# Tidying of the attention stage's vector-side maximum helpers and of names and one PSUM tensor's shape in the middle stage

A Trainium2 kernel in raw Bass, reviewed for correctness before it was run.

## The reference

~~~python
import numpy as np
import jax
import jax.numpy as jnp
def _softmax(x, axis=-1):
    return jax.nn.softmax(x, axis=axis)
def _gelu(x):
    return jax.nn.gelu(x, approximate=True)
def _silu(x):
    return jax.nn.silu(x)
def _sigmoid(x):
    return jax.nn.sigmoid(x)
def _layernorm(x, axis=-1, eps=1e-05):
    m = jnp.mean(x, axis=axis, keepdims=True)
    v = jnp.var(x, axis=axis, keepdims=True)
    return (x - m) / jnp.sqrt(v + eps)
def _scatter_add(tgt, idx, src, axis=0):
    return tgt.at[idx].add(src)
def _segment_sum(src, seg, n):
    return jax.ops.segment_sum(src, seg, n)
kernel_name = 'mk_adaln_d1_jaxref_r4_e1a56e'
def setup_inputs(seed: int=0):
    np.random.seed(seed)
    _w = jnp.asarray
    def _L0_attn_setup():
        import jax, jax.numpy as jnp
        import numpy as np
        MAX_WAVELENGTH = 10000.0
        NEG_INF = -1000000000.0
        def apply_rope(x):
            S, D = (x.shape[1], x.shape[-1])
            inv_freq = 1.0 / MAX_WAVELENGTH ** (jnp.arange(0, D, 2, dtype=jnp.float32) / D)
            t = jnp.arange(S, dtype=jnp.float32)[:, None] * inv_freq[None, :]
            emb = jnp.concatenate([t, t], axis=-1)
            cos = jnp.cos(emb)[None, :, None, :].astype(x.dtype)
            sin = jnp.sin(emb)[None, :, None, :].astype(x.dtype)
            x1, x2 = jnp.split(x, 2, axis=-1)
            rotated = jnp.concatenate([-x2, x1], axis=-1)
            return x * cos + rotated * sin
        key = jax.random.key(seed)
        k1, k2, k3 = jax.random.split(key, 3)
        B, S, dim = (2, 512, 256)
        x = jax.random.normal(k1, (B, S, dim), dtype=jnp.float32)
        w_qkv = jax.random.normal(k2, (dim, 3 * dim), dtype=jnp.float32) * dim ** (-0.5)
        w_proj = jax.random.normal(k3, (dim, dim), dtype=jnp.float32) * dim ** (-0.5)
        b_proj = jnp.zeros((dim,), dtype=jnp.float32)
        return {'x': x, 'w_qkv': w_qkv, 'w_proj': w_proj, 'b_proj': b_proj}
    _L0_attn_in = _L0_attn_setup()
    def _L0_ffn_setup():
        import jax, jax.numpy as jnp
        import numpy as np
        B, S, D = (1, 512, 256)
        E, K, F = (8, 2, 352)
        NS = 2
        SCALE = 2.5
        def _swiglu_mlp(x, wg, wu, wd):
            return jax.nn.silu(x @ wg) * (x @ wu) @ wd
        key = jax.random.key(seed)
        ks = jax.random.split(key, 8)
        s = 0.02
        return {'hidden_states': jax.random.normal(ks[0], (B, S, D), jnp.float32), 'gate_w': jax.random.normal(ks[1], (E, D), jnp.float32) * s, 'w_gate': jax.random.normal(ks[2], (E, D, F), jnp.float32) * s, 'w_up': jax.random.normal(ks[3], (E, D, F), jnp.float32) * s, 'w_down': jax.random.normal(ks[4], (E, F, D), jnp.float32) * s, 'sw_gate': jax.random.normal(ks[5], (D, F * NS), jnp.float32) * s, 'sw_up': jax.random.normal(ks[6], (D, F * NS), jnp.float32) * s, 'sw_down': jax.random.normal(ks[7], (F * NS, D), jnp.float32) * s}
    _L0_ffn_in = _L0_ffn_setup()
    _L0_c = _w((lambda *s: np.random.randn(*s).astype(np.float32) * 0.05)(4, 256))
    _L0_wmod = _w((lambda *s: np.random.randn(*s).astype(np.float32) * 0.05)(256, 6 * 256) * 256 ** (-0.5))
    _d = {'L0_attn_x': _L0_attn_in['x'], 'L0_attn_w_qkv': _L0_attn_in['w_qkv'], 'L0_attn_w_proj': _L0_attn_in['w_proj'], 'L0_attn_b_proj': _L0_attn_in['b_proj'], 'L0_ffn_gate_w': _L0_ffn_in['gate_w'], 'L0_ffn_w_gate': _L0_ffn_in['w_gate'], 'L0_ffn_w_up': _L0_ffn_in['w_up'], 'L0_ffn_w_down': _L0_ffn_in['w_down'], 'L0_ffn_sw_gate': _L0_ffn_in['sw_gate'], 'L0_ffn_sw_up': _L0_ffn_in['sw_up'], 'L0_ffn_sw_down': _L0_ffn_in['sw_down'], 'L0_c': _L0_c, 'L0_wmod': _L0_wmod}
    _x0 = _d['L0_attn_x']
    _d['L0_attn_x'] = jax.random.normal(jax.random.fold_in(jax.random.key(seed), 1), (4, 2048, 256), dtype=_x0.dtype)
    del _x0
    return _d
def reference(L0_attn_x, L0_attn_w_qkv, L0_attn_w_proj, L0_attn_b_proj, L0_ffn_gate_w, L0_ffn_w_gate, L0_ffn_w_up, L0_ffn_w_down, L0_ffn_sw_gate, L0_ffn_sw_up, L0_ffn_sw_down, L0_c, L0_wmod):
    def _L0_attn_ref(x, w_qkv, w_proj, b_proj):
        import jax, jax.numpy as jnp
        import numpy as np
        MAX_WAVELENGTH = 10000.0
        NEG_INF = -1000000000.0
        def apply_rope(x):
            S, D = (x.shape[1], x.shape[-1])
            inv_freq = 1.0 / MAX_WAVELENGTH ** (jnp.arange(0, D, 2, dtype=jnp.float32) / D)
            t = jnp.arange(S, dtype=jnp.float32)[:, None] * inv_freq[None, :]
            emb = jnp.concatenate([t, t], axis=-1)
            cos = jnp.cos(emb)[None, :, None, :].astype(x.dtype)
            sin = jnp.sin(emb)[None, :, None, :].astype(x.dtype)
            x1, x2 = jnp.split(x, 2, axis=-1)
            rotated = jnp.concatenate([-x2, x1], axis=-1)
            return x * cos + rotated * sin
        B, S, dim = x.shape
        heads = 16
        head_dim = dim // heads
        scale = head_dim ** (-0.5)
        qkv = x @ w_qkv
        qkv = qkv.reshape(B, S, 3, heads, head_dim)
        Q, K, V = (qkv[:, :, 0], qkv[:, :, 1], qkv[:, :, 2])
        Q = apply_rope(Q)
        K = apply_rope(K)
        attn = jnp.einsum('bqhd,bkhd->bhqk', Q, K) * scale
        causal = jnp.tril(jnp.ones((S, S), dtype=bool))[None, None]
        attn = jnp.where(causal, attn, jnp.asarray(NEG_INF, attn.dtype))
        attn = jax.nn.softmax(attn, axis=-1)
        out = jnp.einsum('bhqk,bkhd->bqhd', attn, V).reshape(B, S, dim)
        return out @ w_proj + b_proj
    def _L0_ffn_ref(hidden_states, gate_w, w_gate, w_up, w_down, sw_gate, sw_up, sw_down):
        import jax, jax.numpy as jnp
        import numpy as np
        B, S, D = (1, 512, 256)
        E, K, F = (8, 2, 352)
        NS = 2
        SCALE = 2.5
        def _swiglu_mlp(x, wg, wu, wd):
            return jax.nn.silu(x @ wg) * (x @ wu) @ wd
        identity = hidden_states
        x = hidden_states.reshape(-1, hidden_states.shape[-1])
        T = x.shape[0]
        logits = x.astype(jnp.float32) @ gate_w.astype(jnp.float32).T
        scores = jax.nn.softmax(logits, axis=-1)
        topk_w, topk_i = jax.lax.top_k(scores, K)
        topk_w = topk_w / (topk_w.sum(-1, keepdims=True) + 1e-20) * SCALE
        combine = jnp.zeros((T, E), jnp.float32).at[jnp.arange(T)[:, None], topk_i].set(topk_w)
        g = jax.nn.silu(jnp.einsum('td,edf->etf', x, w_gate)) * jnp.einsum('td,edf->etf', x, w_up)
        expert_out = jnp.einsum('etf,efd->etd', g, w_down)
        y = jnp.einsum('te,etd->td', combine, expert_out).astype(x.dtype)
        y = y.reshape(identity.shape)
        return y + _swiglu_mlp(identity, sw_gate, sw_up, sw_down)
    x = L0_attn_x
    mod = (_silu(L0_c) @ L0_wmod).reshape(L0_c.shape[0], 6, 1, -1)
    sa, ca, ga, sb, cb, gb = (mod[:, 0], mod[:, 1], mod[:, 2], mod[:, 3], mod[:, 4], mod[:, 5])
    ga = (2 * (ga >= 0) - 1) * jnp.maximum(jnp.abs(ga), 0.25)
    gb = (2 * (gb >= 0) - 1) * jnp.maximum(jnp.abs(gb), 0.25)
    h = _layernorm(x, axis=-1) * (1 + ca) + sa
    x = x + ga * _L0_attn_ref(h, L0_attn_w_qkv, L0_attn_w_proj, L0_attn_b_proj)
    h = _layernorm(x, axis=-1) * (1 + cb) + sb
    x = x + gb * _L0_ffn_ref(h, L0_ffn_gate_w, L0_ffn_w_gate, L0_ffn_w_up, L0_ffn_w_down, L0_ffn_sw_gate, L0_ffn_sw_up, L0_ffn_sw_down)
    return x
_drawn_inputs = setup_inputs
def setup_inputs(seed=0):
    import zlib
    import numpy as np
    out = dict(_drawn_inputs(seed))
    spreads = {'L0_attn_b_proj': (0.0, 0.303)}
    factors = {'L0_ffn_gate_w': 7.358,
     'L0_ffn_w_gate': 6.468,
     'L0_ffn_w_up': 6.415,
     'L0_ffn_w_down': 6.399,
     'L0_ffn_sw_gate': 8.0,
     'L0_ffn_sw_up': 8.0,
     'L0_ffn_sw_down': 8.0}
    for name, (base, spread) in spreads.items():
        noise = np.random.default_rng([zlib.crc32(name.encode()), seed]).standard_normal(out[name].shape)
        drawn = base * np.exp(spread * noise) if base else spread * noise
        out[name] = jnp.asarray(drawn.astype(out[name].dtype))
    for name, factor in factors.items():
        out[name] = (out[name] * factor).astype(out[name].dtype)
    return out
~~~

## The kernel before

This version passed the check below.

Parts that the change does not touch are left out, as marked.

~~~python
from contextlib import ExitStack
import numpy as np
import concourse.bass as bass
from concourse import mybir
F32 = mybir.dt.float32
BF16 = mybir.dt.bfloat16
F32R = mybir.dt.float32r
U32 = mybir.dt.uint32
ALU = mybir.AluOpType
ACT = mybir.ActivationFunctionType
AX = mybir.AxisListType
ds = bass.ds
P = 128
B, S, D = 4, 2048, 256
DC = D // P
H, HD = 16, 16
HALF = HD // 2
ST = 512
TPS = ST // P
SPB = S // ST
NT = S // P
HG = 4
GROUPS = B * H // HG
GPB = H // HG
VW = 32
ROWS = 96
QPART = (0, 0, 0, 1, 1, 2)
KPART = (0, 1, 2, 0, 1, 0)
PARTS = ("high", "low")
PRODUCTS = ((0, 0), (0, 1), (1, 0))
E, F, FS = 8, 352, 704
EPS = 1e-5
SCALE = HD ** -0.5
ROUTE_SCALE = 2.5
NEG = -1e30
LOWEST = -3e38
GATE_MIN = 0.25
SA, CA, GA, SB_, CB, GB = range(6)
MOD_CHUNKS = [v * DC + c for v in (SA, CA) for c in range(DC)]
M_SA, M_CA = 0, DC
TOPK = 2
NST = B * SPB
REGION = B * S + ST
NB = (TOPK * B * S + E * (ST - 1)) // ST
MOST = B * S // ST
# ... lines 46 to 52 left out
def block_kernel(nc, x, w_qkv, w_proj, b_proj, gate_w, w_gate, w_up, w_down, sw_gate, sw_up, sw_down,
# ... lines 54 to 62 left out
    iota_dram = nc.inline_tensor(np.tile(number, (P, TPS, 1)), "expert_number").ap()
    steps_dram = nc.inline_tensor(np.tile(np.arange(MOST, dtype=np.float32) * ST, (P, E, 1)), "plan_steps").ap()
    plan_dram = nc.inline_tensor(np.tile(np.stack([block_no + 0 * number, number * REGION + block_no * ST,
                                                   number + 0 * block_no]), (P, 1, 1, 1)), "plan_tables").ap()
    qk_dram = nc.dram_tensor("qk_parts", (GROUPS, 2, 3, HG * HD, S), BF16, kind="Internal").ap()
    v_dram = nc.dram_tensor("v_ones", (GROUPS * S, HG * VW), F32, kind="Internal").ap()
    o_dram = nc.dram_tensor("attn_out", (GROUPS * S, HG * HD), F32, kind="Internal").ap()
    x1_dram = nc.dram_tensor("x_mid", (B * S, D), F32, kind="Internal").ap()
    h2_dram = nc.dram_tensor("h2_t", (B * SPB * P, DC * ST), F32, kind="Internal").ap()
    rows_dram = nc.dram_tensor("expert_rows", (E * REGION, D), F32, kind="Internal").ap()
    made_dram = nc.dram_tensor("expert_made", (NB * ST, D), F32, kind="Internal").ap()
    with ExitStack() as whole:
        def keep(name, shape, dt):
            return whole.enter_context(nc.sbuf_tensor(name, shape, dt))
        C = dict(
# ... lines 78 to 98 left out
def setup_stage(nc, C, ident_dram, cond, wmod, gate_w):
    with ExitStack() as ctx:
        def sb(name, shape, dt=F32):
            return ctx.enter_context(nc.sbuf_tensor(name, shape, dt))
        def sem(name):
            return ctx.enter_context(nc.semaphore(name))
# ... lines 105 to 116 left out
        ps_t = ctx.enter_context(nc.psum_tensor("su_ps_t", [P, DC, B], F32))
        ps_gw = ctx.enter_context(nc.psum_tensor("su_ps_gw", [P, DC, E], F32))
        ps_m = ctx.enter_context(nc.psum_tensor("su_ps_m", [P, len(MOD_CHUNKS), B], F32))
        ps_g = ctx.enter_context(nc.psum_tensor("su_ps_g", [P, B, 2, D], F32))
# ... lines 121 to 140 left out
        def _(v):
# ... lines 142 to 154 left out
            v.wait_ge(products, 1)
            v.tensor_copy(mod_t[:, :, :], ps_m[:, :, :]).then_inc(dve, 1)
            v.wait_ge(dve, 5)
            m = mod_t[:, M_CA:M_CA + DC, :]
# ... lines 159 to 163 left out
            v.scalar_tensor_tensor(mag[:, :, :, :].rearrange("p b g d -> p (b g d)"),
                                   ps_g[:, :, :, :].rearrange("p b g d -> p (b g d)"), GATE_MIN,
                                   minus[:, :, :, :].rearrange("p b g d -> p (b g d)"), ALU.max, ALU.max).then_inc(dve, 1)
            v.wait_ge(dve, 8)
            for b in range(B):
# ... lines 169 to 199 left out
def qkv_stage(nc, C, x_flat, w_qkv, cos_dram, sin_dram, qk_dram, v_dram):
    QK = 2 * D
    QC = QK // P
# ... lines 203 to 218 left out
    with ExitStack() as ctx:
        def sb(name, shape, dt=F32):
            return ctx.enter_context(nc.sbuf_tensor(name, shape, dt))
        def ps(name, shape, dt=F32):
            return ctx.enter_context(nc.psum_tensor(name, shape, dt))
        def sem(name):
            return ctx.enter_context(nc.semaphore(name))
# ... lines 226 to 270 left out
        QK_DMAS, V_DMAS = 2 * QC, GPB
# ... lines 272 to 315 left out
        def _(pool):
# ... lines 317 to 334 left out
            def third(u, t, slot):
                pool.wait_ge(part2, u * TPS + (t + 1))
                pool.tensor_tensor(parts[:, slot, 2, :, t * P:(t + 1) * P], rest[:, t, :, :],
                                   parts[:, slot, 1, :, t * P:(t + 1) * P], ALU.subtract).then_inc(part3, 1)
            def run(b, s, more, tile):
                for t in range(TPS):
# ... lines 341 to 349 left out
        def _(v):
# ... lines 351 to 363 left out
            def normalise(u, slot, x_slot):
                v.wait_ge(rstd_done, u + 1)
                for t in range(TPS):
                    ins = v.tensor_scalar(xn[:, slot, t, :], x_in[:, x_slot, t, :], mv[:, t, 0:1], rstd[:, t:t + 1],
                                          ALU.subtract, ALU.mult)
                    ins.then_inc(xn_done, 1)
                v.wait_ge(xn_done, (u + 1) * TPS)
                v.sem_inc(x_read, 1)
            def rope(u, t, tile):
# ... lines 373 to 378 left out
                G = QK // HD
# ... lines 380 to 385 left out
            def leave(u, t, slot):
# ... lines 387 to 389 left out
                v.tensor_tensor(rest[:, t, :, :], ps_x[:, t % 2, :, :],
                                parts[:, slot, 0, :, t * P:(t + 1) * P], ALU.subtract).then_inc(rest_done, 1)
            def run(b, s, more, tile):
                for t in range(TPS):
# ... lines 394 to 486 left out
def attention_stage(nc, C, qk_dram, v_dram, o_dram):
    MROWS = 2
    NQ = SPB
    POSITIONS = [(qt, kc) for qt in reversed(range(NQ)) for kc in range(TPS * (qt + 1))]
    NPOS = len(POSITIONS)
    STEPS = 2 * NPOS
    LAST_OF = [u for u, (qt, kc) in enumerate(POSITIONS) if kc == TPS * (qt + 1) - 1]
    LATE = TPS * (NQ - 1)
    PIECES = [(kt, qi, h) for kt in reversed(range(NQ)) for qi in reversed(range(TPS * kt, NT)) for h in range(HG)]
    LATE_END = 1 + max(i for i, (kt, qi, h) in enumerate(PIECES) if qi >= LATE)
    LATE_LAG = 8
    ITEMS = ["turn rest"] + PIECES[:LATE_END + LATE_LAG] + ["turn late"] + PIECES[LATE_END + LATE_LAG:]
    NITEM = len(ITEMS)
    COUNT = ((HG * TPS, LATE, TPS), (HG * LATE, 0, LATE))
    PSLOTS = 4
    LOADS = 2 * len(QPART)
    MAX_DMAS = MROWS * HG
# ... lines 504 to 506 left out
    with ExitStack() as ctx:
        def sb(name, shape, dt=F32):
            return ctx.enter_context(nc.sbuf_tensor(name, shape, dt))
        def ps(name, shape, dt=F32):
            return ctx.enter_context(nc.psum_tensor(name, shape, dt))
        def sem(name):
            return ctx.enter_context(nc.semaphore(name))
# ... lines 514 to 553 left out
        def _(sp):
# ... lines 555 to 561 left out
            def load_v(g, slot):
                for r in range(NQ):
                    sp.dma_start(vs[:, slot, r * TPS:(r + 1) * TPS, :],
                                 v_dram[ds(g * S + r * ST, ST), :].rearrange("(n p) w -> p n w", p=P)) \
                        .then_inc(v_in[slot], 16)
            def store_max(gm, slot, l):
                n, q0, nq = COUNT[l]
                sp.wait_ge(max_cut, gm * 2 + (l + 1))
                for row, src in ((ROWS, top), (ROWS + 1, low)):
                    for h in range(HG):
                        sp.dma_start(q_st[row:row + 1, slot, h, q0 * P:(q0 + nq) * P],
# ... lines 573 to 607 left out
        def _(pool):
# ... lines 609 to 611 left out
            pool.wait_ge(pool_own, 2)
            pool.affine_select(out=mask_qk[:, :], in_=mask_qk[:, :], compare_op=ALU.is_ge, fill=NEG, base=0,
                               pattern=[[-1, P]], channel_multiplier=1).then_inc(init, 1)
            pool.affine_select(out=mask_kq[:, :], in_=mask_kq[:, :], compare_op=ALU.is_ge, fill=NEG, base=0,
                               pattern=[[1, P]], channel_multiplier=-1).then_inc(init, 1)
            pool.wait_ge(init, 3)
            pool.memset(k_st[ROWS:ROWS + MROWS, :, :, :].rearrange("p s h t -> p (s h t)"), 1.0).then_inc(init, 1)
        @block.scalar
        def _(act):
# ... lines 621 to 626 left out
            with act.Fori(0, GROUPS) as g:
                for u, (qt, kc) in enumerate(POSITIONS):
                    j = max(0, kc - TPS * qt)
                    for pair in range(2):
                        act.wait_ge(scored, g * STEPS + (2 * u + pair + 1))
# ... lines 632 to 634 left out
                                       ps_s[:, pair, :, j * P:ST], ACT.Exp, scale=SCALE).then_inc(exp_done, 1)
                    if u - 1 in LAST_OF:
                        copy_o(g, LAST_OF.index(u - 1))
                copy_o(g, NQ - 1)
        @block.vector
        def _(v):
            v.sem_inc(m_taken, 2)
            v.sem_inc(o_done, 1)
            v.wait_ge(init, 4)
            def piece(gm, what, count):
                kt, qi, h = what
                w = min(ST, (qi + 1) * P - kt * ST)
                dst = piece_late[:, h * TPS + qi - LATE, kt:kt + 1] if qi >= LATE else \
                    piece_rest[:, h * LATE + qi, kt:kt + 1]
                v.wait_ge(m_done, count)
                v.tensor_reduce(dst, ps_m[:, count_slot[0], 0:w], AX.X, ALU.max).then_inc(m_taken, 1)
            count_slot = [0]
            def negate(gm, l, count):
                v.wait_ge(m_taken, count + 2)
                v.tensor_reduce(nmax[l][:, :], (piece_late, piece_rest)[l][:, :, :], AX.X, ALU.max, negate=True) \
                    .then_inc(max_own, 1)
            def cut(gm, l, count, slot):
                n = COUNT[l][0]
                v.wait_ge(m_done, count)
                v.tensor_copy(top[0:n, l, :], ps_m[0:n, slot, 0:P]).then_inc(top_own, 1)
                v.wait_ge(top_own, gm * 2 + (l + 1))
                v.tensor_tensor(low[0:n, l, :], ps_m[0:n, slot, 0:P], top[0:n, l, :], ALU.subtract).then_inc(max_cut, 1)
                v.wait_ge(max_cut, gm * 2 + (l + 1))
                v.sem_inc(m_taken, 1)
            def item(gm, i, base, stored):
                count_slot[0] = (i + 1) % 2
                what = ITEMS[i]
                if what == "turn rest":
                    if stored[1]:
                        v.wait_ge(*stored[1])
                    cut(gm - 1, 1, base + i + 1, count_slot[0])
                elif what == "turn late":
                    if stored[0]:
                        v.wait_ge(*stored[0])
                    cut(gm, 0, base + i + 1, count_slot[0])
                else:
                    piece(gm, what, base + i + 1)
                    if i == LATE_END:
                        negate(gm, 0, base + i + 1)
            def divide(g, k):
                v.wait_ge(o_turned, g * NQ + (k + 1 + 2))
                flat = ps_t[:, :, :].rearrange("p t (h w) -> p (t h) w", w=VW)
                v.reciprocal(o_inv[:, k % 2, :], flat[:, :, HD]).then_inc(inv_own, 1)
                v.wait_ge(inv_own, g * NQ + (k + 1))
                v.wait_ge(o_stored[k % 2], g * (16 * NQ // 2) + 16 * (k // 2 + 1))
                v.tensor_tensor(o_out[:, k % 2, :, :], flat[:, :, 0:HD],
                                o_inv[:, k % 2, :].unsqueeze(2).to_broadcast([P, TPS * HG, HD]), ALU.mult) \
                    .then_inc(o_done, 1)
            def body(it, par, maxima):
                g = it * 2 + par
                base = g * NITEM + (NITEM - 1)
                stored = ((max_in[par][0], (it + 1) * (16 * MAX_DMAS)),
                          (max_in[1 - par][1], (it + 1) * (16 * MAX_DMAS)))
                for u in range(NPOS):
                    for i in items_at(u):
                        if maxima or i == 0:
                            item(g + 1, i, base, stored)
                    if u - 3 in LAST_OF:
                        divide(g, LAST_OF.index(u - 3))
                if maxima:
                    negate(g + 1, 1, base + NITEM)
                divide(g, NQ - 1)
            for i in range(1, NITEM):
                item(0, i, -1, (None, None))
            negate(0, 1, NITEM - 1)
            with v.Fori(0, GROUPS // 2 - 1) as it:
                body(it, 0, True)
                body(it, 1, True)
            body(GROUPS // 2 - 1, 0, True)
            body(GROUPS // 2 - 1, 1, False)
        @block.tensor
        def _(pe):
            pe.sem_inc(pv_done, PSLOTS)
            pe.sem_inc(o_turned, 2)
            pe.wait_ge(init, 4)
            def item(gm, i, base, slot, turn):
                bank = (i + 1) % 2
                what = ITEMS[i]
                pe.wait_ge(m_taken, base + i + 1)
                if isinstance(what, str):
                    l = 1 if what == "turn rest" else 0
                    pe.wait_ge(max_own, (gm - l) * 2 + (l + 1))
                    stand_alone(pe, held)
                    pe.transpose(ps_m[0:COUNT[l][0], bank, 0:P], nmax[l][:, :], ident[:, :]).then_inc(m_done, 1)
                    return
                kt, qi, h = what
                if i == 1 or ITEMS[i - 1][0] != kt:
                    pe.wait_ge(qk_in[slot][kt], turn * (16 * LOADS))
                w = min(ST, (qi + 1) * P - kt * ST)
                diag = kt == qi // TPS
                last = pe.matmul(ps_m[:, bank, 0:w], q_st[0:ROWS, slot, h, qi * P:(qi + 1) * P],
                                 k_st[0:ROWS, slot, h, kt * ST:kt * ST + w], start=True, stop=not diag)
                if diag:
                    last = pe.matmul(ps_m[:, bank, w - P:w], ident_b[:, :], mask_qk[:, :], start=False, stop=True)
                last.then_inc(m_done, 1)
            def scores(g, u, slot, pair):
                qt, kc = POSITIONS[u]
                diag = kc >= TPS * qt
                j = max(0, kc - TPS * qt)
                pe.wait_ge(exp_done, g * STEPS + (2 * u + pair + 1))
                for hh in range(2):
# ... lines 741 to 749 left out
            def values(g, u, slot, pair):
                qt, kc = POSITIONS[u]
                j = max(0, kc - TPS * qt)
                if kc == 0:
                    pe.wait_ge(o_copied, g * NQ + (NQ - 1 - qt + 1))
# ... lines 755 to 767 left out
            def body(it, par, maxima):
                g = it * 2 + par
                base = g * NITEM + (NITEM - 1)
                credits = 1 if par else 0
                for u, (qt, kc) in enumerate(POSITIONS):
# ... lines 773 to 775 left out
                    for step in range(4):
# ... lines 777 to 786 left out
                        for i in todo[len(todo) * step // 4:len(todo) * (step + 1) // 4]:
                            item(g + 1, i, base, 1 - par, it + (1 + par))
                    if u - 2 in LAST_OF:
                        turn_o(g, LAST_OF.index(u - 2))
# ... lines 791 to 801 left out
def middle_stage(nc, C, o_dram, x_flat, w_proj, b_proj, iota_dram, x1_dram, h2_dram,
                 rows_dram, steps_dram, plan_dram):
    FIRST, LAST = -4, NST
    RSLOTS = 4
# ... lines 806 to 815 left out
    with ExitStack() as ctx:
        def sb(name, shape, dt=F32):
            return ctx.enter_context(nc.sbuf_tensor(name, shape, dt))
        def ps(name, shape, dt=F32):
            return ctx.enter_context(nc.psum_tensor(name, shape, dt))
        def sem(name):
            return ctx.enter_context(nc.semaphore(name))
        ident, ga, gate_t, sb_row, cb_row = (C[k] for k in ("ident", "ga", "gate_t", "sb", "cb"))
        count, plan = C["count"], C["plan"]
        wp = sb("wp", [P, DC, D])
        bp = sb("bp", [P, D])
# ... lines 827 to 841 left out
        rows = sb("rows", [P, RSLOTS, TPS, D])
        h2 = sb("h2", [P, 2, DC, ST])
        lg = sb("lg", [P, TPS, E])
        lmax = sb("lmax", [P, TPS])
        ex = sb("ex", [P, TPS, E])
        z = sb("z", [P, TPS])
# ... lines 848 to 875 left out
        plan_f = sb("plan_f", [P, 2, NB])
        pad_f = sb("pad_f", [P, E])
        pad_at = sb("pad_at", [P, E], U32)
        mine = sb("mine", [P, NST * TOPK * TPS, E])
        made_f = sb("made_f", [P, NST * TOPK * TPS])
        zeros = sb("zeros", [P, TPS, D])
        ps_o = ps("ps_o3", [P, DC, ST])
        ps_p = ps("ps_p", [P, TPS, D])
        ps_h = ps("ps_h", [P, DC, ST])
        ps_l = ps("ps_l", [P, 1, TPS, E])
        ps_rank = ps("ps_rank", [P, TPS + 1, E])
        ps_r, ps_all = ps_rank[:, 0:TPS, :], ps_rank[:, TPS, :]
        held = sem("p3_held")
        consts = sem("p3_consts")
        in_done = [sem(f"p3_in{i}") for i in range(2)]
        o_read = sem("p3_o_read")
        xb_done = sem("p3_xb")
        ot_done = sem("p3_ot")
        ot_read = sem("p3_ot_read")
# ... lines 895 to 903 left out
        logits = sem("p3_logits")
        lmax_done = sem("p3_lmax")
        ex_done = sem("p3_ex")
        max_own = sem("p3_max")
        route = sem("p3_route")
        init = sem("p3_init")
        scale_done = sem("p3_scale")
        rows_done = sem("p3_rows")
        chosen_done = sem("p3_chosen")
        ranked = sem("p3_ranked")
        late_own = sem("p3_late_own")
        at_done = sem("p3_at")
        scattered = sem("p3_scattered")
        rows_out = sem("p3_rows_out")
        x1_stored = [sem(f"p3_x1_stored{i}") for i in range(2)]
        h2_stored = [sem(f"p3_h2_stored{i}") for i in range(2)]
        tables_in = sem("p3_tables")
        zeroed = sem("p3_zeroed")
        step_done = sem("p3_step")
        planned = sem("p3_planned")
        padded = sem("p3_padded")
        IN_DMAS = 1 + GPB
        ROUTE = 11
        LATE = 4
        block = ctx.enter_context(nc.Block())
        @block.sync
        def _(sp):
            sp.dma_start(wp[:, :, :], w_proj.rearrange("(c p) n -> p c n", p=P)).then_inc(consts, 16)
            sp.dma_start(bp[:, :], b_proj.rearrange("(o d) -> o d", o=1).to_broadcast([P, D])).then_inc(consts, 16)
            sp.dma_start(iota[:, :, :], iota_dram).then_inc(consts, 16)
            def load(u, slot, b, part):
                sp.wait_ge(o_read, u + 1)
                sp.wait_ge(xb_done, u + 1)
# ... lines 937 to 942 left out
            def run(b, s, has):
# ... lines 944 to 950 left out
                if has(1):
                    sp.wait_ge(h2_done, u * DC + (2 * DC + 2))
                    sp.dma_start(h2_dram[ds((u + 1) * P, P), :], h2[:, (s + 1) % 2, :, :].rearrange("p c t -> p (c t)")) \
                        .then_inc(h2_stored[(s + 1) % 2], 16)
            for slot in range(2):
# ... lines 956 to 972 left out
        def _(pool):
# ... lines 974 to 982 left out
            pool.sem_inc(rows_out, RSLOTS)
            pool.memset(count[:, :], 0.0).then_inc(init, 1)
            pool.memset(ones[:, :], 1.0).then_inc(init, 1)
            pool.memset(strict[:, :], 1.0).then_inc(init, 1)
            pool.wait_ge(init, 3)
            pool.affine_select(out=strict[:, :], in_=strict[:, :], compare_op=ALU.is_ge, fill=0.0, base=-1,
                               pattern=[[1, P]], channel_multiplier=-1).then_inc(init, 1)
            def scatter(u, rslot):
# ... lines 991 to 1024 left out
        def _(act):
            act.sem_inc(ot_done, 2)
            act.sem_inc(h2_done, 2)
            def run(b, s, has):
# ... lines 1029 to 1034 left out
                if has(0):
                    act.wait_ge(lmax_done, u + 1)
                    act.activation(ex[:, :, :], lg[:, :, :], ACT.Exp).then_inc(ex_done, 1)
                if has(1):
                    act.wait_ge(h2_stored[(s + 1) % 2], b * 32 + (16 * ((s + 1) // 2) + 16))
                    for c in range(DC):
                        act.wait_ge(turned, u * DC + (c + 1 + DC))
                        act.activation(h2[:, (s + 1) % 2, c, :], ps_h[:, c, :], ACT.Copy).then_inc(h2_done, 1)
            steps_of(run, act)
        @block.vector
        def _(v):
            v.sem_inc(y_done, 1)
            v.sem_inc(x1_read, 2)
            v.sem_inc(at_done, 1)
            v.wait_ge(init, 4)
            def wide(a, m=E):
                return a.unsqueeze(2).to_broadcast([P, TPS, m])
            def project(u, slot, b):
                v.wait_ge(ot_read, u + 1 + 1)
                v.tensor_tensor(y[:, slot, :, :], ps_p[:, :, :], ga[:, ds(b, 1), :].to_broadcast([P, TPS, D]),
                                ALU.mult).then_inc(y_done, 1)
            def statistics(u, slot):
                v.wait_ge(x1_done, u + 1)
                for t in range(TPS):
                    last = v.bn_stats(stats[:, t, :], x1[:, slot, t, :])
                last.then_inc(dve_own, 1)
                v.wait_ge(dve_own, u + 1)
# ... lines 1062 to 1065 left out
            def normalise(u, slot, rslot, b):
                v.wait_ge(rstd_done, u + 1)
                for t in range(TPS):
                    last = v.tensor_scalar(xn[:, t, :], x1[:, slot, t, :], mv[:, t, 0:1], rstd[:, t:t + 1],
                                           ALU.subtract, ALU.mult)
                last.then_inc(x1_read, 1)
                v.wait_ge(x1_read, u + 1 + 2)
                v.tensor_tensor(scaled[:, :, :], xn[:, :, :], cb_row[:, ds(b, 1), :].to_broadcast([P, TPS, D]),
                                ALU.mult).then_inc(scale_done, 1)
                v.wait_ge(scale_done, u + 1)
                v.wait_ge(rows_out, u + 1)
                v.tensor_tensor(rows[:, rslot, :, :], scaled[:, :, :], sb_row[:, ds(b, 1), :].to_broadcast([P, TPS, D]),
                                ALU.add).then_inc(rows_done, 1)
            def locate(u, rslot):
                n = [0]
                def step(ins):
                    n[0] += 1
                    ins.then_inc(late_own, 1)
                    v.wait_ge(late_own, u * LATE + n[0])
                v.wait_ge(ranked, u + 1)
                v.tensor_copy(totals[:, :], ps_all[:, :])
                step(v.tensor_tensor(place[:, :, :], ps_r, count[:, :].unsqueeze(1).to_broadcast([P, TPS, E]), ALU.add))
                for i in range(TOPK):
                    last = v.tensor_tensor(placed[:, i, :, :], hit[:, i, :, :], place[:, :, :], ALU.mult)
                step(last)
                v.tensor_tensor(count[:, :], totals[:, :], count[:, :], ALU.add)
                step(v.tensor_reduce(rank[:, :, :], placed[:, :, :, :], AX.X, ALU.add))
                v.tensor_copy(C["rank"][:, ds(u * TOPK, TOPK), :], rank[:, :, :])
                v.tensor_copy(C["which"][:, ds(u * TOPK, TOPK), :],
                              which_f[:, :, 0:TOPK].rearrange("p t i -> p i t"))
                step(v.scalar_tensor_tensor(at_f[:, :, :], which_f[:, :, 0:TOPK].rearrange("p t i -> p i t"),
                                            float(REGION), rank[:, :, :], ALU.mult, ALU.add))
                assert n[0] == LATE
                v.tensor_copy(at[:, rslot, :], at_f[:, :, :].rearrange("p i t -> p (i t)")).then_inc(at_done, 1)
                v.wait_ge(at_done, u + 2)
            def less_maximum(u):
                v.wait_ge(logits, u + 1)
                v.tensor_reduce(lmax[:, :], ps_l[:, 0, :, :], AX.X, ALU.max).then_inc(max_own, 1)
                v.wait_ge(max_own, u + 1)
                v.tensor_tensor(lg[:, :, :], ps_l[:, 0, :, :], wide(lmax[:, :]), ALU.subtract).then_inc(lmax_done, 1)
            def choose(u):
                n = [0]
                def step(ins):
                    n[0] += 1
                    ins.then_inc(route, 1)
                    v.wait_ge(route, u * ROUTE + n[0])
                v.wait_ge(ex_done, u + 1)
                step(v.tensor_reduce(z[:, :], ex[:, :, :], AX.X, ALU.add))
                step(v.reciprocal(rz[:, :], z[:, :]))
                step(v.tensor_tensor(sc[:, :, :], ex[:, :, :], wide(rz[:, :]), ALU.mult))
                stand_alone(v, held)
                for t in range(TPS):
                    last = v.max(best[:, t, :], sc[:, t, :])
                step(last)
                stand_alone(v, held)
# ... lines 1121 to 1126 left out
                step(v.reciprocal(r2[:, :], s2[:, :]))
                v.scalar_tensor_tensor(w2[:, :, :], best[:, :, 0:2], ROUTE_SCALE, wide(r2[:, :], 2), ALU.mult, ALU.mult)
                for i in range(TOPK):
                    last = v.tensor_tensor(hit[:, i, :, :], iota[:, :, :], wide(which_f[:, :, i]), ALU.is_equal)
                step(last)
                step(v.tensor_copy(C["weight"][:, ds(u * TPS, TPS), :], w2[:, :, :]))
                v.tensor_tensor(chosen[:, :, :], hit[:, 0, :, :], hit[:, 1, :, :], ALU.add).then_inc(chosen_done, 1)
                assert n[0] == ROUTE
            def run(b, s, has):
                u = b * SPB + s
                if has(2):
                    project(u + 2, s % 2, b + (s + 2) // SPB)
                if has(1):
                    statistics(u + 1, (s + 1) % 2)
                if has(-1):
                    locate(u - 1, (s - 1) % RSLOTS)
                if has(0):
                    less_maximum(u)
                if has(1):
                    normalise(u + 1, (s + 1) % 2, (s + 1) % RSLOTS, b + (s + 1) // SPB)
                if has(0):
# ... lines 1148 to 1151 left out
            n = [0]
            def step(ins):
                n[0] += 1
                ins.then_inc(step_done, 1)
                v.wait_ge(step_done, n[0])
            def each(a):
                return a.unsqueeze(1).to_broadcast([P, NB, E])
            v.wait_ge(tables_in, 32)
            step(v.tensor_tensor(over[:, :, :], count[:, :].unsqueeze(2).to_broadcast([P, E, MOST]), steps[:, :, :],
                                 ALU.is_gt))
            step(v.tensor_reduce(blocks[:, :], over[:, :, :], AX.X, ALU.add))
            step(v.tensor_copy(ends[:, 0, :], blocks[:, :]))
            for k in range(3):
# ... lines 1165 to 1167 left out
            end = ends[:, 3, :]
            step(v.tensor_tensor(start[:, :], end, blocks[:, :], ALU.subtract))
            step(v.tensor_scalar(start_row[:, :], start[:, :], float(ST), None, ALU.mult))
            v.tensor_tensor(past[:, 0, :, :], tables[:, 0, :, :], each(start[:, :]), ALU.is_ge)
            step(v.tensor_tensor(past[:, 1, :, :], tables[:, 0, :, :], each(end), ALU.is_ge))
            v.tensor_tensor(row_e[:, 0, :, :], tables[:, 1, :, :], each(start_row[:, :]), ALU.subtract)
            step(v.tensor_tensor(inside[:, :, :], past[:, 0, :, :], past[:, 1, :, :], ALU.subtract))
            v.tensor_tensor(row_e[:, 0, :, :], row_e[:, 0, :, :], inside[:, :, :], ALU.mult)
            step(v.tensor_tensor(row_e[:, 1, :, :], tables[:, 2, :, :], inside[:, :, :], ALU.mult))
            step(v.tensor_reduce(plan_f[:, :, :], row_e[:, :, :, :], AX.X, ALU.add))
            v.tensor_tensor(pad_f[:, :], tables[:, 1, 0, :], count[:, :], ALU.add)
            step(v.tensor_copy(plan[:, :, :], plan_f[:, :, :]))
            v.tensor_copy(pad_at[:, :], pad_f[:, :]).then_inc(planned, 1)
# ... lines 1181 to 1184 left out
            step(v.tensor_tensor(mine[:, :, :], mine[:, :, :], start_row[:, :].unsqueeze(1).to_broadcast(every),
                                 ALU.mult))
            step(v.tensor_reduce(made_f[:, :], mine[:, :, :], AX.X, ALU.add))
            step(v.tensor_tensor(made_f[:, :], made_f[:, :], C["rank"][:, :, :].rearrange(flat), ALU.add))
            v.tensor_copy(C["made_at"][:, :, :].rearrange(flat), made_f[:, :])
        @block.tensor
        def _(pe):
# ... lines 1192 to 1207 left out
            def back(u, slot, rslot):
                pe.wait_ge(rows_done, u + 1)
                pe.wait_ge(h2_done, u * DC + DC)
                for c in range(DC):
                    for t in range(TPS):
                        last = pe.transpose(ps_h[:, c, t * P:(t + 1) * P], rows[:, rslot, t, c * P:(c + 1) * P], ident[:, :])
                    last.then_inc(turned, 1)
                pe.wait_ge(h2_done, u * DC + (DC + 2))
                for t in range(TPS):
                    for c in range(DC):
                        last = pe.matmul(ps_l[:, 0, t, :], h2[:, slot, c, t * P:(t + 1) * P], gate_t[:, c, :],
                                         start=(c == 0), stop=(c == DC - 1))
                last.then_inc(logits, 1)
            def ranks(u):
                pe.wait_ge(chosen_done, u + 1)
                pe.wait_ge(at_done, u + 1)
                for t in range(TPS + 1):
                    terms = [(ones, before) for before in range(t)] + ([(strict, t)] if t < TPS else [])
                    for i, (lhs, tile) in enumerate(terms):
                        last = pe.matmul(ps_rank[:, t, :], lhs[:, :], chosen[:, tile, :], start=(i == 0),
# ... lines 1228 to 1240 left out
def expert_stage(nc, C, rows_dram, made_dram, w_gate, w_up, w_down):
    NC = -(-F // P)
    full = F // P
    WDMAS = 2 * DC + 2
    with ExitStack() as ctx:
        def sb(name, shape, dt=F32):
            return ctx.enter_context(nc.sbuf_tensor(name, shape, dt))
        def ps(name, shape, dt=F32):
            return ctx.enter_context(nc.psum_tensor(name, shape, dt))
        def sem(name):
            return ctx.enter_context(nc.semaphore(name))
# ... lines 1252 to 1263 left out
        made = sb("made", [P, 2, TPS, D])
        ps_g = ps("ps_g4", [P, 2, ST])
        ps_u = ps("ps_u4", [P, 2, ST])
        ps_d = ps("ps_d4", [P, TPS, D])
        ps_x = ps("ps_x4", [P, DC, ST])
        held = sem("p4_held")
        x_in = [sem(f"p4_x_in{i}") for i in range(2)]
# ... lines 1271 to 1346 left out
        def _(act):
# ... lines 1348 to 1353 left out
            def high_weights(j, slot, turn_no):
                act.wait_ge(w_in[slot], turn_no * (16 * WDMAS))
                act.wait_ge(down_done, j * NC + 1)
                for src, dst in ((wg, wg_p), (wu, wu_p), (wd, wd_p)):
                    act.activation(dst[0][:, slot, :, :], src[:, slot, :, :], ACT.Copy).then_inc(w_high, 1)
            def body(it, slots, last):
                for slot in slots:
# ... lines 1361 to 1375 left out
        def _(v):
# ... lines 1377 to 1390 left out
            def hidden(j, i, half):
# ... lines 1392 to 1398 left out
                v.wait_ge(hid_high, n + 1)
                v.tensor_tensor(hid[1][:, i, :], hid_f[:, half, :], hid[0][:, i, :], ALU.subtract).then_inc(hid_done, 1)
            def body(it, slots, last):
                for slot in slots:
# ... lines 1403 to 1464 left out
def shared_stage(nc, C, h2_dram, x1_dram, made_dram, sw_gate, sw_up, sw_down, out_flat):
    NC = -(-FS // P)
    full = FS // P
    GS = 3
    PICKS = TOPK * TPS
    with ExitStack() as ctx:
        def sb(name, shape, dt=F32):
            return ctx.enter_context(nc.sbuf_tensor(name, shape, dt))
        def ps(name, shape, dt=F32):
            return ctx.enter_context(nc.psum_tensor(name, shape, dt))
        def sem(name):
            return ctx.enter_context(nc.semaphore(name))
# ... lines 1477 to 1526 left out
        W_DMAS = 4
# ... lines 1528 to 1589 left out
        def _(act):
            act.sem_inc(silu_done, 2)
            def high_rows(u, slot, turn_no):
                act.wait_ge(in_done[slot], turn_no * 32)
                act.wait_ge(h2_read, u + 1)
                act.activation(h2_p[0][:, slot, :, :], h2[:, slot, :, :], ACT.Copy).then_inc(h2_high, 1)
            def body(it, last):
                for slot in range(2):
# ... lines 1598 to 1606 left out
            for src, dst in ((wg, wg_p), (wu, wu_p), (wd, wd_p)):
                act.activation(dst[0][:, :, :], src[:, :, :], ACT.Copy).then_inc(w_high, 1)
            high_rows(0, 0, 1)
            with act.Fori(0, NST // 2 - 1) as it:
# ... lines 1611 to 1613 left out
        def _(v):
# ... lines 1615 to 1669 left out
            for k, (src, dst) in enumerate(((wg, wg_p), (wu, wu_p), (wd, wd_p))):
                v.wait_ge(w_high, k + 1)
                v.tensor_tensor(dst[1][:, :, :], src[:, :, :], dst[0][:, :, :], ALU.subtract).then_inc(w_done, 1)
            low_rows(0, 0)
            with v.Fori(0, NST // 2 - 1) as it:
# ... lines 1675 to 1711 left out
_INS = ['L0_attn_x', 'L0_attn_w_qkv', 'L0_attn_w_proj', 'L0_attn_b_proj', 'L0_ffn_gate_w', 'L0_ffn_w_gate',
        'L0_ffn_w_up', 'L0_ffn_w_down', 'L0_ffn_sw_gate', 'L0_ffn_sw_up', 'L0_ffn_sw_down', 'L0_c', 'L0_wmod']
def kernel(**inputs):
# ... lines 1715 to 1720 left out
    for name in _INS:
        a = _np.ascontiguousarray(inputs[name])
        arrays[f"in_{name}_dram"] = a
        args.append(nc.dram_tensor(f"in_{name}_dram", a.shape, _mybir.dt.from_np(a.dtype), kind="ExternalInput").ap())
    args.append(nc.dram_tensor("out_dram", (B, S, D), _mybir.dt.float32, kind="ExternalOutput").ap())
# ... lines 1726 to 1729 left out
~~~

## The change

The change cleans up two stages without meaning to alter the work they issue. In the attention stage, the vector helpers for the row maxima receive their PSUM bank as an argument instead of through a shared one-element list, and unused group arguments are dropped. In the middle stage the logits tensor `ps_l` loses a unit dimension. The semaphore and step count used by `locate` are renamed after it, and the vector helper `project` becomes `gate_projection`.

~~~diff
--- before.py
+++ after.py
@@ -640,43 +640,42 @@
         def _(v):
             v.sem_inc(m_taken, 2)
             v.sem_inc(o_done, 1)
             v.wait_ge(init, 4)
-            def piece(gm, what, count):
+            def piece(what, count, bank):
                 kt, qi, h = what
                 w = min(ST, (qi + 1) * P - kt * ST)
                 dst = piece_late[:, h * TPS + qi - LATE, kt:kt + 1] if qi >= LATE else \
                     piece_rest[:, h * LATE + qi, kt:kt + 1]
                 v.wait_ge(m_done, count)
-                v.tensor_reduce(dst, ps_m[:, count_slot[0], 0:w], AX.X, ALU.max).then_inc(m_taken, 1)
-            count_slot = [0]
-            def negate(gm, l, count):
+                v.tensor_reduce(dst, ps_m[:, bank, 0:w], AX.X, ALU.max).then_inc(m_taken, 1)
+            def negate(l, count):
                 v.wait_ge(m_taken, count + 2)
                 v.tensor_reduce(nmax[l][:, :], (piece_late, piece_rest)[l][:, :, :], AX.X, ALU.max, negate=True) \
                     .then_inc(max_own, 1)
-            def cut(gm, l, count, slot):
+            def cut(gm, l, count, bank):
                 n = COUNT[l][0]
                 v.wait_ge(m_done, count)
-                v.tensor_copy(top[0:n, l, :], ps_m[0:n, slot, 0:P]).then_inc(top_own, 1)
+                v.tensor_copy(top[0:n, l, :], ps_m[0:n, bank, 0:P]).then_inc(top_own, 1)
                 v.wait_ge(top_own, gm * 2 + (l + 1))
-                v.tensor_tensor(low[0:n, l, :], ps_m[0:n, slot, 0:P], top[0:n, l, :], ALU.subtract).then_inc(max_cut, 1)
+                v.tensor_tensor(low[0:n, l, :], ps_m[0:n, bank, 0:P], top[0:n, l, :], ALU.subtract).then_inc(max_cut, 1)
                 v.wait_ge(max_cut, gm * 2 + (l + 1))
                 v.sem_inc(m_taken, 1)
             def item(gm, i, base, stored):
-                count_slot[0] = (i + 1) % 2
+                bank = (i + 1) % 2
                 what = ITEMS[i]
                 if what == "turn rest":
                     if stored[1]:
                         v.wait_ge(*stored[1])
-                    cut(gm - 1, 1, base + i + 1, count_slot[0])
+                    cut(gm - 1, 1, base + i + 1, bank)
                 elif what == "turn late":
                     if stored[0]:
                         v.wait_ge(*stored[0])
-                    cut(gm, 0, base + i + 1, count_slot[0])
+                    cut(gm, 0, base + i + 1, bank)
                 else:
-                    piece(gm, what, base + i + 1)
+                    piece(what, base + i + 1, bank)
                     if i == LATE_END:
-                        negate(gm, 0, base + i + 1)
+                        negate(0, base + i + 1)
             def divide(g, k):
                 v.wait_ge(o_turned, g * NQ + (k + 1 + 2))
                 flat = ps_t[:, :, :].rearrange("p t (h w) -> p (t h) w", w=VW)
                 v.reciprocal(o_inv[:, k % 2, :], flat[:, :, HD]).then_inc(inv_own, 1)
@@ -696,13 +695,13 @@
                             item(g + 1, i, base, stored)
                     if u - 3 in LAST_OF:
                         divide(g, LAST_OF.index(u - 3))
                 if maxima:
-                    negate(g + 1, 1, base + NITEM)
+                    negate(1, base + NITEM)
                 divide(g, NQ - 1)
             for i in range(1, NITEM):
                 item(0, i, -1, (None, None))
-            negate(0, 1, NITEM - 1)
+            negate(1, NITEM - 1)
             with v.Fori(0, GROUPS // 2 - 1) as it:
                 body(it, 0, True)
                 body(it, 1, True)
             body(GROUPS // 2 - 1, 0, True)
@@ -881,9 +880,9 @@
         zeros = sb("zeros", [P, TPS, D])
         ps_o = ps("ps_o3", [P, DC, ST])
         ps_p = ps("ps_p", [P, TPS, D])
         ps_h = ps("ps_h", [P, DC, ST])
-        ps_l = ps("ps_l", [P, 1, TPS, E])
+        ps_l = ps("ps_l", [P, TPS, E])
         ps_rank = ps("ps_rank", [P, TPS + 1, E])
         ps_r, ps_all = ps_rank[:, 0:TPS, :], ps_rank[:, TPS, :]
         held = sem("p3_held")
         consts = sem("p3_consts")
@@ -910,9 +909,9 @@
         scale_done = sem("p3_scale")
         rows_done = sem("p3_rows")
         chosen_done = sem("p3_chosen")
         ranked = sem("p3_ranked")
-        late_own = sem("p3_late_own")
+        locate_own = sem("p3_locate_own")
         at_done = sem("p3_at")
         scattered = sem("p3_scattered")
         rows_out = sem("p3_rows_out")
         x1_stored = [sem(f"p3_x1_stored{i}") for i in range(2)]
@@ -923,9 +922,9 @@
         planned = sem("p3_planned")
         padded = sem("p3_padded")
         IN_DMAS = 1 + GPB
         ROUTE = 11
-        LATE = 4
+        LOCATE = 4
         block = ctx.enter_context(nc.Block())
         @block.sync
         def _(sp):
             sp.dma_start(wp[:, :, :], w_proj.rearrange("(c p) n -> p c n", p=P)).then_inc(consts, 16)
@@ -1048,9 +1047,9 @@
             v.sem_inc(at_done, 1)
             v.wait_ge(init, 4)
             def wide(a, m=E):
                 return a.unsqueeze(2).to_broadcast([P, TPS, m])
-            def project(u, slot, b):
+            def gate_projection(u, slot, b):
                 v.wait_ge(ot_read, u + 1 + 1)
                 v.tensor_tensor(y[:, slot, :, :], ps_p[:, :, :], ga[:, ds(b, 1), :].to_broadcast([P, TPS, D]),
                                 ALU.mult).then_inc(y_done, 1)
             def statistics(u, slot):
@@ -1079,10 +1078,10 @@
             def locate(u, rslot):
                 n = [0]
                 def step(ins):
                     n[0] += 1
-                    ins.then_inc(late_own, 1)
-                    v.wait_ge(late_own, u * LATE + n[0])
+                    ins.then_inc(locate_own, 1)
+                    v.wait_ge(locate_own, u * LOCATE + n[0])
                 v.wait_ge(ranked, u + 1)
                 v.tensor_copy(totals[:, :], ps_all[:, :])
                 step(v.tensor_tensor(place[:, :, :], ps_r, count[:, :].unsqueeze(1).to_broadcast([P, TPS, E]), ALU.add))
                 for i in range(TOPK):
@@ -1094,16 +1093,16 @@
                 v.tensor_copy(C["which"][:, ds(u * TOPK, TOPK), :],
                               which_f[:, :, 0:TOPK].rearrange("p t i -> p i t"))
                 step(v.scalar_tensor_tensor(at_f[:, :, :], which_f[:, :, 0:TOPK].rearrange("p t i -> p i t"),
                                             float(REGION), rank[:, :, :], ALU.mult, ALU.add))
-                assert n[0] == LATE
+                assert n[0] == LOCATE
                 v.tensor_copy(at[:, rslot, :], at_f[:, :, :].rearrange("p i t -> p (i t)")).then_inc(at_done, 1)
                 v.wait_ge(at_done, u + 2)
             def less_maximum(u):
                 v.wait_ge(logits, u + 1)
-                v.tensor_reduce(lmax[:, :], ps_l[:, 0, :, :], AX.X, ALU.max).then_inc(max_own, 1)
+                v.tensor_reduce(lmax[:, :], ps_l[:, :, :], AX.X, ALU.max).then_inc(max_own, 1)
                 v.wait_ge(max_own, u + 1)
-                v.tensor_tensor(lg[:, :, :], ps_l[:, 0, :, :], wide(lmax[:, :]), ALU.subtract).then_inc(lmax_done, 1)
+                v.tensor_tensor(lg[:, :, :], ps_l[:, :, :], wide(lmax[:, :]), ALU.subtract).then_inc(lmax_done, 1)
             def choose(u):
                 n = [0]
                 def step(ins):
                     n[0] += 1
@@ -1134,9 +1133,9 @@
                 assert n[0] == ROUTE
             def run(b, s, has):
                 u = b * SPB + s
                 if has(2):
-                    project(u + 2, s % 2, b + (s + 2) // SPB)
+                    gate_projection(u + 2, s % 2, b + (s + 2) // SPB)
                 if has(1):
                     statistics(u + 1, (s + 1) % 2)
                 if has(-1):
                     locate(u - 1, (s - 1) % RSLOTS)
@@ -1214,9 +1213,9 @@
                     last.then_inc(turned, 1)
                 pe.wait_ge(h2_done, u * DC + (DC + 2))
                 for t in range(TPS):
                     for c in range(DC):
-                        last = pe.matmul(ps_l[:, 0, t, :], h2[:, slot, c, t * P:(t + 1) * P], gate_t[:, c, :],
+                        last = pe.matmul(ps_l[:, t, :], h2[:, slot, c, t * P:(t + 1) * P], gate_t[:, c, :],
                                          start=(c == 0), stop=(c == DC - 1))
                 last.then_inc(logits, 1)
             def ranks(u):
                 pe.wait_ge(chosen_done, u + 1)
~~~

## The check

The check is the build for the chip, then a run in the instruction-level simulator with its race detector on. The run must end, and the outputs must be finite and agree with the reference within bounds. The ways it can end:

A. it passes
B. a data race: two accesses to the same memory (SBUF, PSUM or DRAM) that nothing orders, a PSUM bank conflict among them
C. a semaphore race: a wait that different increments can meet, or an increment or clear that is not ordered with a wait and can change what the wait sees
D. deadlock or hang: instructions wait on each other for ever, whether the build finds the cycle, the simulator stops, or the run times out
E. NaN or inf turns up in an output or on the way
F. wrong values: finite, but they differ from the reference by more than the check allows
G. a read of memory that was never written or still holds another tile's data, or an access out of bounds
H. the build refuses the kernel: no space, an operand or instruction that the hardware rules do not allow, or a check of the builder such as low-precision accumulation
I. the chip stops the program with an error

## The review, before the run

The risk in an edit of this kind is a call that keeps its old argument order, a name left behind, or a view that no longer covers the same bytes. Each is traced below.

**`negate` arguments.** The signature goes from `(gm, l, count)` to `(l, count)`, and there are three calls.
- `negate(gm, 0, base + i + 1)` becomes `negate(0, base + i + 1)`.
- `negate(g + 1, 1, base + NITEM)` becomes `negate(1, base + NITEM)`.
- `negate(0, 1, NITEM - 1)` becomes `negate(1, NITEM - 1)`. Here the dropped 0 is the group and the kept 1 is `l`, which is right.

**Counts behind `negate`.** `PIECES` has (4+8+12+16)·4 = 160 entries, `LATE_END` is 112 and `NITEM` is 162.
- `m_taken` starts at 2. After prologue item 112 it is 114, and the wait is -1+112+1+2 = 114.
- After prologue item 161 it is 163, and the wait is 161+2 = 163.
- In the first loop body `base` is 161. The late wait is 161+113+2 = 276, which is 163+113. The closing wait is 161+162+2 = 325, which is 163+162.

Every wait is met exactly by the engine's own preceding items, as before. `max_own` still gains two per group, late then rest, as the PE wait `(gm - l) * 2 + (l + 1)` expects.

**`piece` and `cut`.** `piece(what, base + i + 1, bank)` matches `piece(what, count, bank)`, and its body never used `gm`. `cut` keeps `gm`, which it needs for the `top_own` and `max_cut` waits. Its two calls still pass `gm - 1` with 1 and `gm` with 0.

**Bank choice.** `bank = (i + 1) % 2` is the expression that used to be stored in `count_slot[0]`. It equals the tensor engine's `bank = (i + 1) % 2`. `NITEM` is even, so item 161 uses bank 0 and the next item 0 uses bank 1, and alternation holds across groups. The list was read only while the same item was being traced, so a local variable gives the same value. The attention vector block is shown whole and no `count_slot` remains. PE refills a bank only after `pe.wait_ge(m_taken, base + i + 1)`, which is untouched.

**`ps_l` shape.** Both [P, 1, 4, 8] and [P, 4, 8] hold 32 fp32 values, 128 bytes per partition. Element (t, e) stays at t·8+e. The matmul output `ps_l[:, t, :]` is still [P, 8] and lies within one bank. `ps_l[:, :, :]` is [P, 4, 8], so the `AX.X` reduction gives [P, 4] for `lmax`, and `wide(lmax[:, :])` matches it. All four references changed together: the declaration, two vector reads and the matmul.

Other full three-dimensional operands, such as `ex[:, :, :]` into `z`, already use this form. The declared size and allocation order are unchanged, so PSUM demand is too. The Trainium skill's page "PSUM — Partial Sum Buffer" says a starting matmul clears written-bits over its bank. The sequence of `start=(c == 0)` groups per `t` is the same, so nothing new follows from that.

**`ps_l` ordering.** `logits` still orders the matmuls before the vector reads. The chain through `lmax_done`, the exponential and the routing is not edited.

**`locate`.** It has four `step` calls: place, placed, rank and `at_f`. `LOCATE = 4`, the wait is `u * LOCATE + n[0]`, and the assertion uses the same name. The semaphore is declared, incremented and awaited as `locate_own`. It is vector-only, so no other engine should hold the old name. The attention stage's separate `LATE = TPS * (NQ - 1)` is untouched.

**`gate_projection`.** The definition and the call under `has(2)` agree. Arguments and waits are unchanged.

**Numerics, DMA and uninitialised reads.** No operation, dtype or address changes, so the previous version's coverage and accuracy carry over.

**Least trusted place.** An old middle-stage name (`late_own`, `LATE`, `project`) surviving in a left-out line would stop the build with a name error. Every visible use is converted, and the names' roles are local to the vector block, so this is unlikely.

Chances: A 97%, B 0.5%, C 0.3%, D 0.4%, E 0.1%, F 0.5%, G 0.2%, H 0.9%, I 0.1%.

Forecast: A.

## The result

The version passed the check.

## Why

The same check passed the version before. What needs explaining is only whether the edit changes what is built, and in the printed lines it changes names, argument passing and one tensor's declared shape, not work.

**`negate`.** The dropped argument is the group, which the body never used. `l` still picks both source and target in `v.tensor_reduce(nmax[l][:, :], (piece_late, piece_rest)[l][:, :, :], ...)`. The prologue call `negate(0, 1, NITEM - 1)` has become `negate(1, NITEM - 1)`.

Keeping the 0 instead of the 1 would have reduced `piece_late` a second time and left `nmax[1]` unwritten for group 0. The wait would still have been met and `max_own` would still have reached two, so the tensor engine would have transposed an `nmax[1]` that the stage had not written. That slip was not run.

**Counts.** With 160 pieces, `LATE_END` is 112 and `NITEM` is 162. `m_taken` starts at 2.
- Prologue: 114 against a wait of 114 after item 112, and 163 against 163 after item 161.
- First loop body, `base` 161: 276 against 276, and 325 against 325.

Each wait equals the increments the vector engine has already queued, so it also orders the reduction after the last `piece` write. A count one too high would wait for an item queued later on the same engine, and the engine would stop. That slip was not run.

**Bank.** The vector side computes `bank = (i + 1) % 2`, as the tensor side does. The old list was set at the start of each `item` and read only within that call, so the local carries the same number. The wait on `m_done` orders the read after the matmul. `pe.wait_ge(m_taken, base + i + 1)` lets the tensor engine refill a bank only when the item two back has been taken.

With `i % 2` on the vector side, item i would read the bank that item i+1 fills, and between two pieces in a row no printed wait would order that write after the read. That slip was not run.

**`ps_l`.** Element (t, e) sits at t·8+e in both shapes, and the tensor takes 128 bytes per partition in both. The matmul output is still [P, 8], and the reduction over `AX.X` still gives [P, 4] for `lmax`. The declaration and all three printed uses changed together. The waits on `logits` and `max_own` are unedited.

**`locate`.** There are four `step` calls and `LOCATE = 4`, and `assert n[0] == LOCATE` ties the two together when the kernel is built. With a multiplier of 3 and no assertion, the first wait at u = 1 would ask for 4, which the four steps of u = 0 had already supplied. It would then order nothing. That slip was not run.

**What the evidence does not settle.** Some lines of the middle stage are left out, so the reading alone cannot exclude an old name there. The passing build shows that no line it executed uses a name left undefined. The two instruction streams were not compared, so their identity is inferred from the printed code. No timing is shown.

## On a chip

Nothing shown ran on a chip. The Trainium skill's page "PSUM — Partial Sum Buffer" says that two engines in the same bank and quadrant at once raise an error and can spoil data, so silicon relies on the same `m_done`/`m_taken` and `logits` orderings. By the code, this edit leaves those orderings as they were.

## The review in hindsight

The review forecast a pass and was right. Two steps decided it. The first listed all three `negate` calls and noted for the prologue call that "the dropped 0 is the group and the kept 1 is `l`". Both values there are small integers, so a wrong drop could have gone unnoticed.

The second worked the `m_taken` waits out as numbers: 114, 163, 276 and 325. Those figures hold when recomputed from `PIECES`, `LATE_END` and `NITEM`. They show that the counts passed to `negate` are still the right ones in the prologue and the first loop body, and each later body that calls `negate` adds 162 to both sides.

The bank argument was also closed by code. It compared the vector expression with the tensor engine's own and checked that an even `NITEM` keeps the banks alternating across groups.

The one doubt it kept, an old name in a left-out line of the middle stage, could not be settled from the printed lines. The review named it and gave it a small chance. No real flaw shows in the reasoning.

## What to carry to other kernels

When a helper loses or reorders a parameter, list every call and name what each remaining argument now binds to, above all where the values are small integers that could fit either place. When shared trace-time state becomes a local value, check that it was set and read within the same call, and that the other engine computes the same slot. When a unit dimension leaves a PSUM tensor, compare element offsets, total size and every use, including the matmul's output. A step count tied by an assertion to the multiplier in a wait catches a mismatch while the kernel is being built.
